# A change to a kernel

A Trainium2 kernel in raw Bass. Each change is traced through the code before it is run; then its result is given, and at the end why.

## The inputs

From the reference program:

~~~python
kernel_name = 'mk_adj_resnorm_d4_adj_256_d163e9'
~~~

The reference program's inputs, by name, type and shape:

~~~text
x: float32 [128, 64, 256]
adj: float32 [64, 64]
L0_gnn_W1: float32 [256, 128]
L0_gnn_b1: float32 [128]
L0_gnn_W2: float32 [128, 256]
L0_gnn_b2: float32 [256]
L1_gnn_Wg0: float32 [256, 256]
L1_gnn_bg0: float32 [256]
L1_gnn_Wg1: float32 [256, 256]
L1_gnn_bg1: float32 [256]
L1_gnn_Wih: float32 [4, 1024, 256]
L1_gnn_Whh: float32 [4, 1024, 256]
L1_gnn_bih: float32 [4, 1024]
L1_gnn_bhh: float32 [4, 1024]
L2_gnn_W1: float32 [512, 256]
L2_gnn_b1: float32 [512]
L2_gnn_g1: float32 [512]
L2_gnn_be1: float32 [512]
L2_gnn_W2: float32 [256, 512]
L2_gnn_b2: float32 [256]
L2_gnn_g2: float32 [256]
L2_gnn_be2: float32 [256]
L3_gnn_Wq: float32 [256, 128]
L3_gnn_bq: float32 [128]
L3_gnn_Wk: float32 [256, 128]
L3_gnn_bk: float32 [128]
L3_gnn_Wv: float32 [256, 128]
L3_gnn_bv: float32 [128]
L3_gnn_Wo: float32 [128, 256]
L3_gnn_bo: float32 [256]
L3_gnn_alpha: float32 []
L3_gnn_gamma: float32 []
~~~

## The kernel

This version passes the check below. Parts that the changes do not touch are left out, as marked.

~~~python
from contextlib import ExitStack
import concourse.bass as bass
import numpy as np
from concourse import mybir
F32, F32R = mybir.dt.float32, mybir.dt.float32r
ALU = mybir.AluOpType
ACT = mybir.ActivationFunctionType
AX_X = mybir.AxisListType.X
NODES = 64
LEAF = 16
LEAVES = NODES // LEAF
FIRST_SWEEPS = 2 * LEAF
# ... lines 13 to 17 left out
BATCH, WIDTH = 128, 256
TOKENS = BATCH * NODES
TILE = 128
TILES = 4
GROUP = TILE * TILES
GROUPS = TOKENS // GROUP
KD = WIDTH // 128
# ... lines 25 to 31 left out
def tables():
    r = np.arange(128)
    m, n = np.meshgrid(np.arange(NODES), np.arange(NODES), indexing="ij")
    k16 = np.arange(LEAF)
    cuts = [[LEAF - 1, 3 * LEAF - 1], [2 * LEAF - 1]]
    def merge_rows(level, off):
        width = 2 * LEAF << level
        return np.array([[row == cuts[level][lane // width] + off for lane in range(NODES)] for row in range(NODES)])
    every = {
        "ident": r[:, None] == r[None, :],
        "ident2": r[:, None] % NODES == np.arange(NODES)[None, :],
# ... lines 43 to 49 left out
        "unit": k16[None, :] == np.arange(NODES)[:, None] % LEAF,
        "flip": k16[None, :] == LEAF - 1 - np.arange(NODES)[:, None] % LEAF,
        "cut": np.isin(np.arange(NODES), [LEAF - 1, 2 * LEAF - 1, 3 * LEAF - 1])[:, None],
        "cutnext": np.isin(np.arange(NODES), [LEAF, 2 * LEAF, 3 * LEAF])[:, None],
        "half": m // (2 * LEAF) == n // (2 * LEAF),
# ... lines 55 to 57 left out
    at, parts, where = 0, [], {}
    for name, a in every.items():
        full = np.zeros((128, a.shape[1]), np.float32)
        full[:a.shape[0]] = a
        where[name] = (at, a.shape[0], a.shape[1])
        at += a.shape[1]
# ... lines 64 to 88 left out
def tridiagonalise(nc, ctx, t, sym, qT, ps, diag, sub, sup):
    N, STEPS, SPAN = NODES, NODES - 2, 8
# ... lines 91 to 94 left out
    rows = [sb(f"row{i}", [N, N]) for i in range(2)]
# ... lines 96 to 116 left out
    with nc.Block() as block:
        @block.vector
        def _(dve):
# ... lines 120 to 134 left out
            def row(i):
                after(("factor", i - 1), ("mixed", i - 1))
                stt(rows[i % 2][:, i + 1:], rows[(i - 1) % 2][:, i + 1:], col("factor", i - 1), mixed[:, i + 1:], ALU.mult,
# ... lines 138 to 143 left out
            def norm2(i):
                r, e = rows[i % 2], i + 1
# ... lines 146 to 155 left out
            def r_col(i):
                r, e = rows[i % 2], i + 1
# ... lines 158 to 172 left out
            def update(i):
                after(("x", i), ("minus_S", i))
                stt(sym[:, i + 1:], rows[i % 2][:, i + 1:], col("x", i), minus_S[:, i + 1:], ALU.mult,
                    ALU.subtract).then_inc(s_ready, 1)
            def scalars(i):
                head = rows[i % 2][:, i + 1:i + 2]
# ... lines 179 to 191 left out
            def uy(i):
                r, e = rows[i % 2], i + 1
# ... lines 194 to 206 left out
            def mix(i):
# ... lines 208 to 216 left out
            dve.tensor_copy(rows[0][:, 1:], own[1][:, 1:]).then_inc(chain[0], mark("row", 0))
            dve.tensor_copy(qT[:, :], ident).then_inc(begun, 1)
            dve.sem_inc(s_ready, 1)
            for i in range(STEPS):
# ... lines 221 to 236 left out
                if i + 1 < STEPS:
                    mix(i)
# ... lines 239 to 256 left out
        def _(act):
# ... lines 258 to 265 left out
            for i in range(STEPS):
                r, e = rows[i % 2], i + 1
# ... lines 268 to 314 left out
def split_leaves(nc, ctx, t, ps, diag, sub, sup, leaf):
    def sb(name, shape):
        return ctx.enter_context(nc.sbuf_tensor("lf_" + name, shape, F32))
    N = NODES
# ... lines 319 to 323 left out
    rows = ps[0:N, 0, 0:3 * N].rearrange("p (a n) -> p a n", a=3)
# ... lines 325 to 329 left out
    with nc.Block() as block:
        @block.vector
        def _(dve):
# ... lines 333 to 342 left out
            dve.tensor_reduce(most, rows[:, 0, :], AX_X, ALU.max).then_inc(chain, done.one())
# ... lines 344 to 372 left out
            dve.tensor_scalar(leaf["turn"], leaf["qr"], 2.0, -1.0, ALU.mult, ALU.add).then_inc(chain, done.one())
# ... lines 374 to 400 left out
        def _(pe):
            ident = t["ident"][0:N, 0:N]
            pe.wait_ge(cols_ready, 1)
            pe.matmul(rows[:, 0, :], leaf["start"].to_broadcast([N, N]), ident, start=True,
# ... lines 405 to 408 left out
def sweep_leaves(nc, ctx, t, ps, leaf):
    N, L, n1, SPAN, BASE = NODES, LEAF, LEAF - 1, 4, 2
# ... lines 411 to 432 left out
    one = sb("one", 2)
# ... lines 434 to 825 left out
def merge(nc, ctx, t, ps, leaf, lam, zbig, level):
    N = NODES
# ... lines 828 to 835 left out
    one = sb("one", [N, len(names1)])
# ... lines 837 to 847 left out
    with nc.Block() as block:
        @block.vector
        def _(dve):
# ... lines 851 to 861 left out
            tt(junk[:, :], drow[:, :], t["half"][:, :] if level == 0 else t["ones"][0:N, 0:N],
# ... lines 863 to 1031 left out
def eigenvectors(nc, ctx, t, ps, sym, u2):
    N = NODES
# ... lines 1034 to 1060 left out
    with nc.Block() as block:
# ... lines 1062 to 1067 left out
        def _(dve):
            for half in range(2):
                dve.tensor_copy(qT2[:, half, :], qT[:, :]).then_inc(q_moved, 1)
# ... lines 1071 to 1073 left out
def block_diagonal(dve, chain, done, out, src):
    for half in range(2):
        rows = slice(NODES * half, NODES * (half + 1))
        dve.tensor_copy(out[rows, NODES * half:NODES * (half + 1)], src[rows, :]).then_inc(chain, done.one())
def prepare(nc, ctx, t, ps, m, adj, adjT, bg0, alpha, gamma, sym):
    N = NODES
# ... lines 1080 to 1082 left out
    rows = sb("rows", [128, 4, N])
    names = ("outdeg", "indeg", "own", "deg", "live", "safe", "dinv", "deg2", "dinv2", "parent", "mix", "half")
# ... lines 1085 to 1090 left out
    with nc.Block() as block:
        @block.gpsimd
        def _(pool):
            pool.memset(c["half"], -0.5).then_inc(half_ready, 1)
            pool.wait_ge(half_ready, 1)
            pool.wait_ge(deg_ready, 2)
            pool.tensor_tensor(c["dinv"], c["safe"], c["half"], ALU.pow).then_inc(dinv_ready, 1)
            pool.tensor_tensor(c["dinv2"], c["deg2"], c["half"], ALU.pow).then_inc(dinv_ready, 1)
        @block.tensor
        def _(pe):
            pe.wait_ge(cols_ready, 1)
            for i, name in enumerate(("dinv", "dinv2", "mix", "outdeg")):
# ... lines 1103 to 1106 left out
        def _(dve):
# ... lines 1108 to 1122 left out
            dve.tensor_copy(c["mix"], c["parent"]).then_inc(chain, done.one())
# ... lines 1124 to 1128 left out
            dve.tensor_copy(rows[:, :, :], rowps).then_inc(chain, done.one())
# ... lines 1130 to 1135 left out
            stt(lap[:, :], lap[:, :], c["dinv"], rows[:, 0, :], ALU.mult, ALU.mult).then_inc(chain, done.one())
            stt(lapT[:, :], lapT[:, :], c["dinv"], rows[:, 0, :], ALU.mult, ALU.mult).then_inc(chain, done.one())
            stt(work[:, :], work[:, :], c["dinv2"], rows[:, 1, :], ALU.mult, ALU.mult).then_inc(chain, done.one())
# ... lines 1139 to 1146 left out
            tt(work[:, :], work[:, :], rows[:, 2, :], ALU.mult).then_inc(chain, done.one())
# ... lines 1148 to 1162 left out
            block_diagonal(dve, chain, done, m["spread"], u2)
            dve.wait_ge(chain, done.n)
            dve.sem_inc(ready, 1)
            dve.wait_ge(turned, 1)
            dve.tensor_copy(m["spreadT"][:, :], ps[:, 0, 0:128]).then_inc(chain, done.one())
            dve.wait_ge(chain, done.n)
        @block.tensor
        def _(pe):
            pe.wait_ge(ready, 1)
            pe.transpose(ps[:, 0, 0:128], m["spread"][:, :], t["ident"][:, :]).then_inc(turned, 1)
class LayerNorm:
    def __init__(self, nc, ctx, name):
        def sb(n, shape):
            return ctx.enter_context(nc.sbuf_tensor(name + n, shape, F32))
        self.r = sb("r", [128, TILES, WIDTH])
        self.stats, self.mean = sb("stats", [128, TILES, 6]), sb("mean", [128, TILES, 2])
        self.var, self.rstd, self.half, self.minus_mean, self.shift = (
            sb(n, [128, TILES, 1]) for n in ("var", "rstd", "half", "minus_mean", "shift"))
        self.chain, self.var_ready, self.rstd_ready, self.half_ready, self.powered, self.r_free, self.written = (
            ctx.semaphore(name + s) for s in (
                "chain", "var_ready", "rstd_ready", "half_ready", "powered", "r_free", "written"))
    def begin(self, pool):
        pool.memset(self.half[:, :, :], -0.5).then_inc(self.half_ready, 1)
        pool.wait_ge(self.half_ready, 1)
    def power(self, pool):
        pool.wait_ge(self.var_ready, 1)
        pool.sem_clear(self.var_ready)
        pool.tensor_tensor(self.rstd[:, :, :], self.var[:, :, :], self.half[:, :, :],
                           ALU.pow).then_inc(self.powered, 1)
        pool.wait_ge(self.powered, 1)
        pool.sem_clear(self.powered)
        pool.tensor_tensor(self.shift[:, :, :], self.minus_mean[:, :, :], self.rstd[:, :, :],
                           ALU.mult).then_inc(self.rstd_ready, 1)
    def add(self, dve, psum, residual):
        dve.wait_ge(self.r_free, 1)
        dve.sem_clear(self.r_free)
        dve.sem_clear(self.chain)
        dve.tensor_tensor(self.r[:, :, :], psum, residual, ALU.add).then_inc(self.chain, 1)
        dve.wait_ge(self.chain, 1)
    def statistics(self, dve):
        for i in range(TILES):
            dve.bn_stats(self.stats[:, i, :], self.r[:, i, :]).then_inc(self.chain, 1)
        dve.wait_ge(self.chain, 1 + TILES)
        for i in range(TILES):
            dve.bn_aggr(self.mean[:, i, :], self.stats[:, i, :]).then_inc(self.chain, 1)
        dve.wait_ge(self.chain, 1 + 2 * TILES)
        dve.tensor_scalar(self.minus_mean[:, :, :], self.mean[:, :, 0:1], -1.0, None, ALU.mult)
        dve.tensor_scalar(self.var[:, :, :], self.mean[:, :, 1:2], NORM_EPS, None,
                          ALU.add).then_inc(self.var_ready, 1)
    def normalise(self, eng, out, vector=False):
        eng.wait_ge(self.rstd_ready, 1)
        eng.sem_clear(self.rstd_ready)
        eng.sem_clear(self.written)
        for i in range(TILES):
            if vector:
                eng.tensor_scalar(out[:, i, :], self.r[:, i, :], self.rstd[:, i, :], self.shift[:, i, :], ALU.mult,
                                  ALU.add).then_inc(self.written, 1)
            else:
                eng.activation(out[:, i, :], self.r[:, i, :], ACT.Identity, bias=self.shift[:, i, :],
                               scale=self.rstd[:, i, :]).then_inc(self.written, 1)
        eng.wait_ge(self.written, TILES)
        eng.sem_inc(self.r_free, 1)
def group(big, g):
    return big[:, :, bass.ds(g * GROUP, GROUP)]
def tiles(x, g):
    return x[:, bass.ds(g * TILES, TILES), :]
def spectral_and_mixing(nc, ctx, t, ps, m, w, x, residual, big):
    def sb(name, shape):
        return ctx.enter_context(nc.sbuf_tensor("s_" + name, shape, F32))
    xin, agg0, hid, y = sb("xin", [128, TILES, WIDTH]), sb("agg0", [128, KD, GROUP]), sb("hid", [128, GROUP]), sb("y", [128, TILES, WIDTH])
    x1, agg1, g1sum, h1, h2sum = (sb("x1", [128, TILES, WIDTH]), sb("agg1", [128, KD, GROUP]),
                                  sb("g1sum", [128, TILES, WIDTH]), sb("h1", [128, TILES, WIDTH]), sb("h2sum", [128, KD, GROUP]))
    ln = LayerNorm(nc, ctx, "s_ln")
    (xin_ready, a0_ready, a0_moved, hid_ready, hid_moved, y_ready, y_moved, z_ready, x1_ready, x1_tostore, x1_stored,
     a1_ready, a1_moved, g_ready, g_summed, h1_ready, b_ready, b_moved, c_ready, c_summed, c_free, chain, xin_free,
     c_used, x1_written, z_free) = (
        ctx.semaphore("s_" + s) for s in (
            "xin_ready", "a0_ready", "a0_moved", "hid_ready", "hid_moved", "y_ready", "y_moved", "z_ready", "x1_ready",
            "x1_tostore", "x1_stored", "a1_ready", "a1_moved", "g_ready", "g_summed", "h1_ready", "b_ready", "b_moved",
            "c_ready", "c_summed", "c_free", "chain", "xin_free", "c_used", "x1_written", "z_free"))
# ... lines 1243 to 1256 stand in the diff
                pe.sem_clear(xin_ready)
                aggregate(xin, m["spread"], A0, a0_ready)
            def hidden():
                pe.wait_ge(a0_moved, 1)
                pe.sem_clear(a0_moved)
                pe.sem_inc(xin_free, 1)
                for k in range(KD):
                    mm = pe.matmul(H, w["w1"][:, k, :], agg0[:, k, :], start=k == 0, stop=k == KD - 1)
                mm.then_inc(hid_ready, 1)
            def out0():
                pe.wait_ge(hid_moved, 1)
                pe.sem_clear(hid_moved)
                for i in range(TILES):
                    mm = pe.matmul(Y[:, i, :], hid[:, i * TILE:(i + 1) * TILE], w["w2"][:, :], start=True, stop=True)
                mm.then_inc(y_ready, 1)
            def back0(pair_in_use):
                if pair_in_use:
                    pe.wait_ge(c_free, 1)
                    pe.sem_clear(c_free)
                pe.wait_ge(y_moved, 1)
                pe.sem_clear(y_moved)
                for i in range(0, TILES, 2):
                    mm = pe.matmul(Z[:, i:i + 2, :], m["spreadT"][:, :], y[:, i:i + 2, :], start=True, stop=True)
                mm.then_inc(z_ready, 1)
            def a1():
                pe.wait_ge(x1_ready, 1)
                pe.sem_clear(x1_ready)
                aggregate(x1, m["mixT"], A1, a1_ready)
            def conv1():
                pe.wait_ge(a1_moved, 1)
                pe.sem_clear(a1_moved)
                for i in range(TILES):
                    for k in range(KD):
                        mm = pe.matmul(G[:, i, :], agg1[:, k, i * TILE:(i + 1) * TILE], w["wg0"][:, k, :],
                                       start=k == 0, stop=k == KD - 1)
                mm.then_inc(g_ready, 1)
            def a2():
                pe.wait_ge(h1_ready, 1)
                pe.sem_clear(h1_ready)
                aggregate(h1, m["mixT"], B, b_ready)
            def conv2():
                pe.wait_ge(b_moved, 1)
                pe.sem_clear(b_moved)
                for j in range(KD):
                    for k in range(KD):
                        mm = pe.matmul(C[:, j, :], w["wg1"][:, k, j * 128:(j + 1) * 128], agg1[:, k, :],
                                       start=k == 0, stop=k == KD - 1)
                mm.then_inc(c_ready, 1)
            def step(layer0, second, third, ahead):
                if layer0:
                    hidden()
                if second:
                    pe.wait_ge(z_free, 1)
                    pe.sem_clear(z_free)
                if third:
                    conv2()
                if second:
                    a1()
                if layer0:
                    out0()
                if second:
                    conv1()
                if layer0:
                    back0(pair_in_use=third)
                if ahead:
                    a0()
                if second:
                    a2()
            a0()
            step(True, False, False, True)
            step(True, True, False, True)
            with pe.Fori(2, GROUPS - 1):
                step(True, True, True, True)
            step(True, True, True, False)
            pe.wait_ge(z_free, 1)
            pe.sem_clear(z_free)
            conv2()
            a1()
            conv1()
            a2()
            conv2()
        @block.scalar
        def _(act):
            def move(src, dst, taken, given, func=ACT.Copy, **more):
                act.wait_ge(taken, 1)
# ... lines 1342 to 1356 stand in the diff
                act.activation(group(big, g), h2sum[:, :, :], ACT.Relu).then_inc(c_used, 1)
            def step(g, layer0, second_group, third_group, ahead):
                if layer0:
                    relu0()
                if third_group:
                    relu2(g - 2)
                if second_group:
                    second()
                    relu1()
                if ahead:
                    first()
                if second_group:
                    third()
            first()
            step(0, True, False, False, True)
            step(1, True, True, False, True)
            with act.Fori(2, GROUPS - 1) as g:
                step(g, True, True, True, True)
            step(GROUPS - 1, True, True, True, False)
            step(GROUPS, False, True, True, False)
            step(GROUPS + 1, False, False, True, False)
        @block.vector
        def _(dve):
            def bias0():
                dve.wait_ge(y_ready, 1)
                dve.sem_clear(y_ready)
                dve.tensor_tensor(y[:, :, :], Y, w["b2"][:, None, :].to_broadcast([128, TILES, WIDTH]),
                                  ALU.add).then_inc(y_moved, 1)
            def norm0(g):
                dve.wait_ge(z_ready, 1)
                dve.sem_clear(z_ready)
                ln.add(dve, Z, tiles(x, g))
                dve.sem_inc(z_free, 1)
                ln.statistics(dve)
                dve.wait_ge(x1_stored, 1)
                dve.sem_clear(x1_stored)
                ln.normalise(dve, x1, vector=True)
                dve.sem_inc(x1_ready, 1)
                dve.sem_inc(x1_tostore, 1)
            def bias1():
                dve.wait_ge(g_ready, 1)
                dve.sem_clear(g_ready)
                dve.tensor_tensor(g1sum[:, :, :], G, m["rowbias"][:, None, :].to_broadcast([128, TILES, WIDTH]),
                                  ALU.add).then_inc(g_summed, 1)
            def bias2():
                dve.wait_ge(c_ready, 1)
                dve.sem_clear(c_ready)
                dve.wait_ge(c_used, 1)
                dve.sem_clear(c_used)
                reps = GROUP // NODES
                for j in range(KD):
                    ins = dve.scalar_tensor_tensor(
                        h2sum[:, j, :].rearrange("p (b n) -> p b n", b=reps),
                        m["outrow"][:, None, :].to_broadcast([128, reps, NODES]), w["bg1"][:, j:j + 1],
                        C[:, j, :].rearrange("p (b n) -> p b n", b=reps), ALU.mult, ALU.add).then_inc(chain, 1)
                dve.wait_ge(chain, 2)
                dve.sem_clear(chain)
                dve.sem_inc(c_summed, 1)
                dve.sem_inc(c_free, 1)
            def step(g, layer0, second, third):
                if third:
                    bias2()
                if layer0:
                    bias0()
                if second:
                    bias1()
                if layer0:
                    norm0(g)
            dve.sem_inc(ln.r_free, 1)
            dve.sem_inc(c_used, 1)
            step(0, True, False, False)
            step(1, True, True, False)
            with dve.Fori(2, GROUPS) as g:
                step(g, True, True, True)
            step(GROUPS, False, True, True)
            step(GROUPS + 1, False, False, True)
        @block.gpsimd
        def _(pool):
            def stage(g):
                pool.tensor_copy(xin[:, :, :], tiles(x, g)).then_inc(xin_ready, 1)
# ... lines 1437 to 1455 left out
class Windows:
    def __init__(self, big, p):
        self.big, self.p = big, p
        self.batches = (8, 16, 16, 32)[p - 1]
        self.per = NODES // p
# ... lines 1461 to 1463 left out
    def nodes(self, k, u, step):
        flat = self.big[:, k, bass.ds(u * (self.batches * NODES), self.batches * NODES)]
        if self.per * self.p == NODES:
            return flat.rearrange("q (w s) -> q w s", s=self.p)[:, :, step]
        return flat.rearrange("q (b r) -> q b r", r=NODES)[:, :, step:self.per * self.p:self.p]
    def windows(self, ap):
        if self.per * self.p == NODES:
            return ap[:, 0:self.n]
        return ap[:, 0:self.n].rearrange("q (b w) -> q b w", w=self.per)
def lstm(nc, ctx, ps, big, sources, biases):
# ... lines 1474 to 1477 left out
    I, FG, G, O = range(4)
    MATRIX = KD * 4 * WIDTH
# ... lines 1480 to 1492 left out
    def high_of(eng, p, at, src):
        return eng.tensor_copy(weights[p % 2][:, HIGH, bass.ds(at, src.shape[1])].bitcast(F32R), src)
    def low_of(eng, p, at, src):
        high, low = (weights[p % 2][:, part, bass.ds(at, src.shape[1])] for part in PARTS)
        return eng.tensor_tensor(low.bitcast(F32R), src, high, ALU.subtract)
# ... lines 1498 to 1517 left out
    with nc.Block() as block:
# ... lines 1519 to 1535 left out
        def _(pe):
            for cut in cuts.values():
# ... lines 1538 to 1542 left out
                def product(j, gate, matrix, src, k, w_part, part, start, stop):
                    at = matrix * MATRIX + (k * 4 + gate) * WIDTH + j * 128
                    return pe.matmul(ps[:, 4 * j + gate, 0:n], w[:, w_part, at:at + 128].bitcast(F32R),
                                     src[:, part, k, 0:n].bitcast(F32R), start=start, stop=stop)
                def of_nodes(j, step, src):
                    for gate in gate_order(step):
                        for k in range(KD):
                            for w_part, part in PASSES:
                                mm = product(j, gate, 0, src, k, w_part, part, k == 0 and w_part == part,
                                             step == 0 and k == KD - 1 and part == LOW)
                    return mm
                def of_state(src):
                    def rounded(j, k):
                        for gate in gate_order(1):
                            for w_part in PARTS:
                                product(j, gate, 1, src, k, w_part, HIGH, False, False)
                    def rest(j, k, last):
                        for gate in gate_order(1):
                            mm = product(j, gate, 1, src, k, HIGH, LOW, False, last)
# ... lines 1562 to 1593 left out
        def _(act):
            for cut in cuts.values():
# ... lines 1596 to 1600 left out
                def move(j, gate, given):
                    act.activation(gates[:, j, gate, 0:n], ps[:, 4 * j + gate, 0:n],
                                   ACT.Tanh if gate == G else ACT.Sigmoid,
                                   bias=bias[:, gate * KD + j:gate * KD + j + 1]).then_inc(given, 1)
                def inputs(j):
# ... lines 1606 to 1609 left out
                    move(j, I, gates_moved[j])
                    move(j, G, gates_moved[j])
                def rest(j, step):
                    if step:
                        move(j, FG, gates_moved[j])
                    move(j, O, banks_free[j])
# ... lines 1616 to 1723 left out
class CountedNorm:
    def __init__(self, nc, ctx, name):
# ... lines 1726 to 1729 left out
        self.var, self.rstd, self.half, self.minus_mean, self.shift = (
            sb(n, [128, TILES, 1]) for n in ("var", "rstd", "half", "minus_mean", "shift"))
# ... lines 1732 to 1734 left out
    def begin(self, pool):
        pool.memset(self.half[:, :, :], -0.5).then_inc(self.half_ready, 1)
        pool.wait_ge(self.half_ready, 1)
    def power(self, pool, g):
        pool.wait_ge(self.var_ready, g + 1)
        pool.tensor_tensor(self.rstd[:, :, :], self.var[:, :, :], self.half[:, :, :],
# ... lines 1741 to 1769 left out
def join_and_widen(nc, ctx, t, ps, m, w, x, residual, normed, big, stats):
# ... lines 1771 to 1776 left out
    agg = sb("agg", [128, 2, 2, KD, GROUP])
# ... lines 1778 to 1786 left out
    with nc.Block() as block:
        @block.tensor
        def _(pe):
            def turn(g):
                if g:
                    pe.wait_ge(ln.added, g)
                for k in range(KD):
                    for i in range(TILES):
                        at = g * GROUP + i * TILE
                        mm = pe.transpose(T[:, i, k * 128:(k + 1) * 128], big[:, k, at:at + TILE], t["ident"][:, :])
                mm.then_inc(t_ready, 1)
            def aggregate(g):
# ... lines 1799 to 1801 left out
                for k in range(KD):
                    for i in range(TILES):
                        mm = pe.matmul(A[:, k, i * TILE:(i + 1) * TILE], x2[g % 2][:, i, k * 128:(k + 1) * 128],
                                       m["hatT"][:, :], start=True, stop=True)
                mm.then_inc(a_ready, 1)
            def widen(g):
                pe.wait_ge(lowed, g + 1)
                for c in range(FC2):
                    if g:
                        pe.wait_ge(f_moved, FC2 * (g - 1) + c + 1)
                    for k in range(KD):
                        at = k * HID2 + c * 128
                        for w_part, part in ((HIGH, HIGH), (HIGH, LOW), (LOW, HIGH)):
                            mm = pe.matmul(W[:, c, :], w["w1"][:, w_part, at:at + 128].bitcast(F32R),
                                           agg[:, g % 2, part, k, :].bitcast(F32R),
# ... lines 1817 to 1826 left out
        def _(act):
            def high(g):
                act.wait_ge(a_ready, g + 1)
                act.activation(agg[:, g % 2, HIGH].bitcast(F32R), A, ACT.Copy).then_inc(highed, 1)
# ... lines 1831 to 1850 left out
        def _(dve):
# ... lines 1852 to 1856 left out
            def low(g):
                dve.wait_ge(highed, g + 1)
                dve.tensor_tensor(agg[:, g % 2, LOW].bitcast(F32R), A, agg[:, g % 2, HIGH],
# ... lines 1860 to 1886 left out
def batch_norm(nc, ctx, name, stats, chunks, bias, gain, shift, scale, offset):
    with Stage(nc) as own:
        def sb(n, shape):
            return own.enter_context(nc.sbuf_tensor(name + n, shape, F32))
        mv, var, half, mean, diff = (sb("mv", [128, chunks, 2]), sb("var", [128, chunks, 1]),
                                     sb("half", [128, chunks, 1]), sb("mean", [128, chunks]), sb("diff", [128, chunks]))
        chain, var_ready, power_ready, half_ready = (own.semaphore(name + s) for s in (
            "chain", "var_ready", "power_ready", "half_ready"))
        with nc.Block() as block:
# ... lines 1896 to 1914 left out
            def _(pool):
                pool.memset(half[:, :, :], -0.5).then_inc(half_ready, 1)
                pool.wait_ge(half_ready, 1)
                pool.wait_ge(var_ready, 1)
                pool.tensor_tensor(var[:, :, :], var[:, :, :], half[:, :, :], ALU.pow).then_inc(power_ready, 1)
def split_weights(nc, ctx, raw, parts):
    chain = ctx.semaphore("sp_chain")
    with nc.Block() as block:
        @block.vector
        def _(dve):
            done = Count()
            for src, dst in zip(raw, parts):
                dve.tensor_copy(dst[:, 0, :].bitcast(F32R), src).then_inc(chain, done.one())
                dve.wait_ge(chain, done.n)
                dve.tensor_tensor(dst[:, 1, :].bitcast(F32R), src, dst[:, 0, :], ALU.subtract).then_inc(chain, done.one())
            dve.wait_ge(chain, done.n)
def normalised_products(nc, ctx, ps, w, x, normed, big, scale, offset, stats):
# ... lines 1932 to 1941 left out
    with nc.Block() as block:
        @block.tensor
        def _(pe):
            for g in range(GROUPS):
                if g >= 2:
                    pe.wait_ge(o_moved, g - 1)
                for c in range(FC2):
                    pe.wait_ge(lowed, FC2 * g + c + 1)
                    for j in range(KD):
                        at = c * WIDTH + j * 128
                        for w_part, part in PASSES:
                            mm = pe.matmul(O[g % 2][:, j, :], w["w2"][:, w_part, at:at + 128].bitcast(F32R),
# ... lines 1954 to 2002 left out
def attention(nc, ctx, t, ps, m, w, x, big, scale, offset, out):
# ... lines 2004 to 2009 left out
    s, s2, top, e, den, rden = (sb("s", [128, TILES, NODES]), sb("s2", [128, TILES, NODES]), sb("top", [128, TILES, 1]),
                                sb("e", [128, TILES, TILE]), sb("den", [128, TILES]), sb("rden", [128, 2, TILES]))
    eT, av, refined, xb = (sb("eT", [128, TILES, TILE]), sb("av", [128, GROUP]), sb("refined", [128, TILES, WIDTH]),
# ... lines 2013 to 2023 left out
    R, T, F = (pair.rearrange("p a (b n) -> p (a b) n", b=2) for pair in (R, T, F))
    Q, K, S = QK[:, 0, :], QK[:, 1, :], pairs[2][:, 0, 0:TILES * NODES].rearrange("p (a n) -> p a n", a=TILES)
    ET, V = (pairs[3][:, 0, :].rearrange("p (a n) -> p a n", a=TILES) for _ in range(2))
    AV = pairs[3][:, 1, :]
    wide = [128, TILES, NODES]
    halves = [slice(0, NODES), slice(NODES, 128)]
    out_v = out.rearrange("(g t a) n d -> g (a n) t d", t=TILES, a=TILE // NODES)
    with nc.Block() as block:
        @block.tensor
        def _(pe):
            def turn(pair_in_use):
# ... lines 2035 to 2039 left out
                for k in range(KD):
                    for i in range(TILES):
                        mm = pe.transpose(T[:, i, k * 128:(k + 1) * 128], h[:, k, i * TILE:(i + 1) * TILE],
                                          t["ident"][:, :])
                mm.then_inc(t_ready, 1)
            def turn_x3(pair_in_use):
# ... lines 2046 to 2050 left out
                for k in range(KD):
                    for i in range(TILES):
                        mm = pe.transpose(XT[:, k, i * TILE:(i + 1) * TILE], x3[:, i, k * 128:(k + 1) * 128],
# ... lines 2054 to 2062 left out
            def project_v():
                for i in range(TILES):
                    for k in range(KD):
                        mm = pe.matmul(V[:, i, :], xT[:, k, i * TILE:(i + 1) * TILE], w["wv"][:, k, :],
                                       start=k == 0, stop=k == KD - 1)
                mm.then_inc(v_ready, 1)
            def scores():
                pe.wait_ge(q_moved, 1)
                pe.sem_clear(q_moved)
                for i in range(TILES):
                    for half in halves:
                        cols = slice(i * TILE + half.start, i * TILE + half.stop)
                        mm = pe.matmul(S[half, i, :], q[:, cols], k_[:, cols], start=True, stop=True)
# ... lines 2076 to 2084 left out
            def attend():
                pe.wait_ge(eT_moved, 1)
                pe.sem_clear(eT_moved)
                for i in range(TILES):
                    mm = pe.matmul(AV[:, i * TILE:(i + 1) * TILE], v[:, i, :], eT[:, i, :], start=True, stop=True)
                mm.then_inc(av_ready, 1)
            def refine():
                pe.wait_ge(av_moved, 1)
                pe.sem_clear(av_moved)
                for i in range(TILES):
                    mm = pe.matmul(R[:, i, :], av[:, i * TILE:(i + 1) * TILE], w["wo"][:, :], start=True, stop=True)
# ... lines 2096 to 2133 left out
        def _(act):
            def move(src, dst, taken, given):
                act.wait_ge(taken, 1)
                act.sem_clear(taken)
                act.activation(dst, src, ACT.Copy).then_inc(given, 1)
# ... lines 2139 to 2148 left out
            def move_e():
                move(ET, eT[:, :, :], eT_ready, eT_moved)
            def move_xT():
                move(XT, xT[:, :, :], x3t_ready, xT_moved)
            def move_av():
                move(AV, av[:, :], av_ready, av_moved)
# ... lines 2155 to 2162 left out
            def exponentials():
# ... lines 2164 to 2166 left out
                for half in halves:
                    act.activation(e[half, :, half], s[half, :, :], ACT.Exp).then_inc(act_chain, 1)
# ... lines 2169 to 2337 left out
def kernel_body(nc, x_in, adj_in, adjT_in, tab_in, W, out, where):
    with Stage(nc) as ctx:
# ... lines 2340 to 2344 left out
        ps = ctx.enter_context(nc.psum_tensor("ps", [128, 8, 512], F32))
        tab = sb("tab", [128, tab_in.shape[1]])
        t = {name: tab[0:rows, at:at + width] for name, (at, rows, width) in where.items()}
        m = {name: sb("m_" + name, [128, 128]) for name in ("spread", "spreadT", "mixT", "hatT", "finT")}
        m |= {name: sb("m_" + name, [128, NODES]) for name in ("outrow", "scoreadd", "keep", "masked")}
# ... lines 2350 to 2358 left out
        c, at = {}, 0
        for name, size in sizes.items():
            c[name] = cols[:, at:at + size]
            at += size
        early = ctx.enter_context(ExitStack())
        x = sb("x", [128, TOKENS // TILE, WIDTH], early)
        with Stage(nc) as first:
            adj, adjT = sb("adj", [128, NODES], first), sb("adjT", [128, NODES], first)
            bg0 = sb("bg0", [128, WIDTH], first)
            sym, u2 = sb("sym", [NODES, NODES], first), sb("u2", [128, NODES], first)
            with nc.Block() as block:
                @block.sync
                def _(sp):
                    n = 0
                    sp.dma_start(tab[:, :], tab_in).then_inc(loaded, 16)
                    for half in range(2):
                        rows = slice(NODES * half, NODES * (half + 1))
                        sp.dma_start(adj[rows, :], adj_in).then_inc(loaded, 16)
                        sp.dma_start(adjT[rows, :], adjT_in).then_inc(loaded, 16)
# ... lines 2378 to 2382 left out
                    per = TOKENS // TILE // parts
                    x_v = x_in.rearrange("(t a) n d -> (a n) t d", a=TILE // NODES)
# ... lines 2385 to 2387 left out
                def _(act):
                    with nc.allow_non_contiguous_dma(reason="small biases"):
                        for name, src in (("b1", "L0_gnn_b1"), ("bg1", "L1_gnn_bg1"), ("b2_1", "L2_gnn_b1"),
# ... lines 2391 to 2393 left out
                            act.dma_start(c[name], W[src].rearrange("(c q) -> q c", q=128)).then_inc(w_loaded, 16)
                        for i, src in enumerate(("L1_gnn_bih", "L1_gnn_bhh")):
                            for p in range(SKIPS):
                                act.dma_start(biases2[:, i, p, :],
                                              W[src][p].rearrange("(c q) -> q c", q=128)).then_inc(w_loaded, 16)
# ... lines 2399 to 2428 left out
        x = sb("x_late", [128, TOKENS // TILE, WIDTH])
# ... lines 2430 to 2464 left out
def kernel(**inputs):
# ... lines 2466 to 2470 left out
    both = np.stack([np.asarray(inputs[name]) for name in _LSTM]).reshape(2, SKIPS, 4 * WIDTH, KD, 128)
# ... lines 2472 to 2483 left out
    out = nc.dram_tensor("out", (BATCH, NODES, WIDTH), F32, kind="ExternalOutput").ap()
# ... lines 2485 to 2488 left out
~~~

## The check

Each version is built for the chip and then run in the instruction-level simulator with its race detector on. The run must end, and the outputs must be finite and agree with the reference within bounds. A version can fail by a data race, a semaphore race, a deadlock, NaN or inf, wrong values, a read of memory that it has not written, or a refusal by the build. The simulator fills memory that was never written with NaN and refuses most reads of bytes that still belong to an earlier tile. The race detector takes semaphore waits and drains, with what follows from them, as order. Queue order serves between TensorE's matmuls and transposes, except in the row-tile case below; on another engine it does not order a compute instruction's write after an earlier compute instruction's read, whatever the distance. It also counts as data races, when nothing orders them, two engines on one PSUM bank and 32-partition quadrant, reads included; two matmuls from different row tiles of one tiling mode into one bank and quadrant; and two Pool instructions in which different Q7 cores both read or both write the same 16 partitions, the cores being counted from each operand's start partition. A wait on an engine's compute instruction covers its earlier compute instructions. Most reads of SBUF or PSUM bytes last written under another tensor's name are refused, padding included.

## Change 1, to the kernel above

~~~diff
--- before.py
+++ after.py
@@ -1243,14 +1243,20 @@
     pairs = [ps[:, 2 * i:2 * i + 2, :] for i in range(4)]
     H, C, A1, Y, G, Z, A0, B = pairs[0][:, 0, :], pairs[1], pairs[2], pairs[3], pairs[0], pairs[1], pairs[2], pairs[3]
     Y, G, Z = (pair.rearrange("p a (b n) -> p (a b) n", b=2) for pair in (Y, G, Z))
+    def by_half(pair):
+        return pair.rearrange("p h (a n) -> p a h n", n=NODES)
+    def in_order(agg):
+        return agg[:, :, :].rearrange("p k n -> p (k n)").rearrange("p (a h n) -> p a h n", h=2, n=NODES)
     with nc.Block() as block:
         @block.tensor
         def _(pe):
             def aggregate(src, mix, out, ready):
                 for k in range(KD):
                     for i in range(TILES):
-                        mm = pe.matmul(out[:, k, i * TILE:(i + 1) * TILE], src[:, i, k * 128:(k + 1) * 128], mix[:, :],
-                                       start=True, stop=True)
+                        for half in range(2):
+                            rows, at = slice(NODES * half, NODES * (half + 1)), (k * TILES + i) * NODES
+                            mm = pe.matmul(out[:, half, at:at + NODES], src[rows, i, k * 128:(k + 1) * 128],
+                                           mix[rows, rows], start=True, stop=True)
                 mm.then_inc(ready, 1)
             def a0():
                 pe.wait_ge(xin_ready, 1)
@@ -1342,15 +1348,15 @@
                 act.sem_clear(taken)
                 act.activation(dst, src, func, **more).then_inc(given, 1)
             def first():
-                move(A0, agg0[:, :, :], a0_ready, a0_moved)
+                move(by_half(A0), in_order(agg0), a0_ready, a0_moved)
             def relu0():
                 move(H, hid[:, :], hid_ready, hid_moved, ACT.Relu, bias=w["b1"])
             def second():
-                move(A1, agg1[:, :, :], a1_ready, a1_moved)
+                move(by_half(A1), in_order(agg1), a1_ready, a1_moved)
             def relu1():
                 move(g1sum[:, :, :], h1[:, :, :], g_summed, h1_ready, ACT.Relu)
             def third():
-                move(B, agg1[:, :, :], b_ready, b_moved)
+                move(by_half(B), in_order(agg1), b_ready, b_moved)
             def relu2(g):
                 act.wait_ge(c_summed, 1)
                 act.sem_clear(c_summed)
~~~

### Trace

1. Hunks in the diff's order.
 - New helpers. `by_half(pair)` views a PSUM pair [128, 2, 512] as [128, a, h, 64]. `in_order(agg)` views an SBUF [128, KD, GROUP] tensor as [128, a, h, 64].
 - `aggregate`: each 128-row matmul becomes two 64-row matmuls. They write `out[:, half, at:at + NODES]` with `at = (k * TILES + i) * NODES`. It serves A0 and A1 (pairs[2], banks 4 and 5) and B (pairs[3], banks 6 and 7). The semaphores `a0_ready`, `a1_ready` and `b_ready` still get one increment each.
 - `first`, `second`, `third`: the ScalarE moves use the new views on both sides, with their semaphores unchanged.

2. Matmul shapes. The stationary operand `src[rows, i, k * 128:(k + 1) * 128]` is [64, 128] and the moving operand `mix[rows, rows]` is [64, 64], so the output is [128, 64]. For half 0 both operands start at partition 0, and for half 1 both start at partition 64. These are permitted row starts, and both operands agree on the row tile. The output starts at partition 0 and covers 128 partitions, so the column tile is 0. One output is 64 fp32 wide, inside one bank.

3. Output columns by hand.
 - First trip, k=0, i=0: `at`=0, columns 0..63 of bank 4 (half 0) and of bank 5 (half 1).
 - Middle trip, k=1, i=0: `at`=256, columns 256..319.
 - Last trip, k=1, i=3: `at`=7*64=448, columns 448..511.
 The eight slots fill 512 columns of each bank exactly, with no overlap and no gap. Every word that the move reads has therefore been written.

4. Do the views agree? In `by_half`, (a, h, n) reads pair column h*512 + a*64 + n, with a = k*4+i. In `in_order`, the flat column is a*128 + h*64 + n = k*512 + i*128 + h*64 + n. Consumers read `agg0[:, k, :]` and `agg1[:, k, i * TILE:(i + 1) * TILE]`, where tile i's token h*64+n stands at i*128+h*64+n. For k=1, i=3, h=1, n=63 the source is bank 5 column 511 and the destination is flat column 1023, inside the 1024. The orders match. `agg0` and `agg1` are contiguous [128, 2, 512] tensors, so merging `(k n)` is a plain view.

5. Is the product the same? The old matmul gave out[c, n] = sum over 128 rows of src[t, c]*mix[t, n]. The new one drops rows of the other half, which is right only if `mix` is block diagonal. For `m["spread"]`, `block_diagonal` writes only `out[rows, NODES * half:NODES * (half + 1)]`, which is exactly `[rows, rows]`. For `m["mixT"]` the writing lines are left out. A tile holds two batches of 64 nodes and the adjacency is loaded once into each half of the partitions, so mixing tokens across batches would be wrong for the reference. The old product with this matrix passed, hence its off-diagonal blocks must contribute nothing. The values survive on that ground.

6. Could two row tiles meet in one bank? The half-0 matmuls are row tile 0 and the half-1 ones row tile 64, issued alternately with nothing between them. The PSUM page of the Trainium skill says that different row tiles writing one bank and quadrant collide. Here `out[:, half, ...]` sends row tile 0 to bank 4 or 6 and row tile 64 to bank 5 or 7, always. A0, A1 and B keep the same parity, so even an a1 or a2 never puts the other row tile in the same bank. The index `half` closes this one.

7. `start=True` on each matmul clears the written-bits of its own bank and quadrants, not the data. Each output is a single product with `stop=True` and nothing later adds onto it. Earlier slots in the bank keep their data, so the clearing does no harm.

8. Completion. Only the last `mm` (k=1, i=3, half 1, row tile 64) carries `mm.then_inc(ready, 1)`. Does that cover row tile 0's matmuls in the even bank? The Trainium skill's TensorE page states that matmuls start and end in program order even across tiles, and that one increment on the last is sound. The check also counts a wait on an engine's compute instruction as covering its earlier compute instructions. ScalarE's read of both banks is ordered.

9. Handovers with 128-row matmuls and among aggregates, since queue order should not be leaned on across row tiles.
 - Banks 6, 7: Y by `out0`, then B by `a2`. In step(1), `back0` runs `pe.wait_ge(y_moved, 1)` before `a2`, so VectorE has read Y. B then Y: in step 2 `conv2` waits `b_moved` before `out0`.
 - Tail: `conv2` waits `b_moved`, then `a1`, `conv1`, `a2`, `conv2`; the second B follows the first B's move.
 - Banks 4, 5: A0 then A1. `hidden` waits `a0_moved` before `a1`. A1 then A0: `conv1` waits `a1_moved` before `a0`. In step(0) the second `a0` follows `hidden`'s wait. In the tail, `a1` follows the last step's `conv1`.
 All handovers pass through a wait.

10. Other banks in flight: H and G (banks 0, 1) and C and Z (banks 2, 3) are untouched by `aggregate`. ScalarE reading banks 4 and 5 while `out0` writes 6 and 7 shares no bank. In step 2, `first()` reads A0 while `a2` writes banks 6 and 7, again disjoint.

11. Source reuse. `xin_free` is given after `a0_moved`, which implies that both halves' reads are done. `x1` is rewritten by VectorE after `z_ready`, from a `back0` issued after `a1`, so that wait covers the added matmuls. `agg1` timing against `conv1` and `conv2` is unchanged.

12. Operand legality of the moves. Partition dim 0 is 128. The later dims are a=8 step 64, h=2 step 512, n=64 step 1 on the PSUM side, three free dims, which fits the four-dimensional operand layout. The steps 512 and 64 fit 16 bits, and the pattern stays in the pair's 1024 words. The dtype is fp32 throughout. The old move already spanned two banks in one instruction. Element counts are equal, 8*2*64 = 1024.

13. Names: `A0` and `B` are raw `pairs` entries; only Y, G and Z are rearranged, so `by_half` receives [128, 2, 512]. The local `rows, at` shadow nothing used in that block. No allocation is added, so space does not move.

14. Weighing. No fault is found. The riskiest new access is the pair of concurrent row-tile matmuls, closed by `out[:, half, at:at + NODES]`, which gives each row tile its own bank. The remaining doubt is the unseen writer of `mixT` and build handling of the four-dim views. The forecast is a pass.

Verdict before the run: it passes the check (chance of passing: 90 in 100).

### Result

The version passed the check. It also gave the right result on a Trainium2 chip.

## Why change 1 passed

A near version failed with a data race:

~~~text
PsumBankConflict: PSUM bank conflict (core 0): PE WRITE(ps) and the earlier PE WRITE(ps) both use PSUM bank 5, partitions 0-31, and nothing orders them: the earlier instruction is PE instruction #338 and engine PE is only synchronized with PE instructions through #336. PSUM collision: two Tensor Engine matmuls from different row tiles (stationary operands at SBUF partitions 64 and 0, tiling mode 64x128) write the same PSUM bank quadrant (partitions 0-127 and 0-127) without ordering. The PE array runs different row tiles of one tiling mode concurrently; on trn2 this is NRT error 1004 (PSUM_COLLISION) at 4 or more fp32 columns per matmul and silently wrong sums at 1-2 columns.
[cut]
~~~

From that version to this one (the hunks that bear on the fault; one other is left out):

~~~diff
--- before.py
+++ after.py
@@ -1244,15 +1244,17 @@
     H, C, A1, Y, G, Z, A0, B = pairs[0][:, 0, :], pairs[1], pairs[2], pairs[3], pairs[0], pairs[1], pairs[2], pairs[3]
     Y, G, Z = (pair.rearrange("p a (b n) -> p (a b) n", b=2) for pair in (Y, G, Z))
+    def by_half(pair):
+        return pair.rearrange("p h (a n) -> p a h n", n=NODES)
+    def in_order(agg):
+        return agg[:, :, :].rearrange("p k n -> p (k n)").rearrange("p (a h n) -> p a h n", h=2, n=NODES)
     with nc.Block() as block:
         @block.tensor
         def _(pe):
             def aggregate(src, mix, out, ready):
-                for i in range(TILES):
-                    for turn in range(KD):
+                for k in range(KD):
+                    for i in range(TILES):
                         for half in range(2):
-                            k = (half + turn) % KD
-                            rows = slice(NODES * half, NODES * (half + 1))
-                            at = i * TILE + half * NODES
-                            mm = pe.matmul(out[:, k, at:at + NODES], src[rows, i, k * 128:(k + 1) * 128],
+                            rows, at = slice(NODES * half, NODES * (half + 1)), (k * TILES + i) * NODES
+                            mm = pe.matmul(out[:, half, at:at + NODES], src[rows, i, k * 128:(k + 1) * 128],
                                            mix[rows, rows], start=True, stop=True)
                 mm.then_inc(ready, 1)
~~~

The risk lies in splitting each `aggregate` product into two 64-row matmuls. They are row tiles starting at partitions 0 and 64, issued alternately with no wait between them. The Trainium skill's PSUM page and the message give the rule: different row tiles of one tiling mode must not write one bank and quadrant unordered. `out[:, half, at:at + NODES]` keeps it. In A0 and A1 half 0 always writes bank 4 and half 1 bank 5, and in B banks 6 and 7. `at = (k * TILES + i) * NODES` gives eight slots of 64 columns, 512 in all, and `by_half` and `in_order` restore the token order.

The near version picked the bank with `k = (half + turn) % KD` and wrote `out[:, k, at:at + NODES]`. For each i it wrote half 0 to bank 4, half 1 to bank 5, half 0 to bank 5, half 1 to bank 4. Bank 5 thus took row tile 64 and at once row tile 0, as the message reports for bank 5 with stationary operands at 64 and 0. The earlier one, #338, is likely the half-1 write of turn 0, and the reporting one the half-0 write of turn 1. Disjoint columns gave no protection, since the rule goes by bank and quadrant.

The trace in hindsight. The forecast was right. Step 6 decided it: the index `half` ties each row tile to its own bank, the exact property that the near version lacked. Step 9 added the handovers through `y_moved`, `b_moved`, `a0_moved` and `a1_moved`, which hold when recounted, as do steps 3 and 4 (bank 5 column 511, flat column 1023). Step 5 rested on left-out lines: it inferred that `mixT` is block diagonal from the earlier pass and the two-batch tile. The correct values in simulator and on the chip settle that for these inputs, together with the doubt about the build taking the four-dimensional views.

To carry over. When a matmul is split into row tiles with no wait between them, list the bank of each matmul in issue order, and check that no bank and quadrant receives two different row tiles, even at disjoint columns. Then check that the evacuation view restores the order its readers expect.
